# A change to a kernel

A Trainium2 kernel in raw Bass. Each change is traced through the code before it is run; then its result is given, and at the end why.

## The inputs

The reference program's inputs, by name, type and shape:

~~~text
x: float32 [16, 128, 128]
ctx_1024: float32 [16, 128, 128]
g_xattn: float32 [2]
g_ffn: float32 [2]
L0_xattn_w_q: float32 [128, 128]
L0_xattn_b_q: float32 [128]
L0_xattn_w_k: float32 [128, 128]
L0_xattn_b_k: float32 [128]
L0_xattn_w_v: float32 [128, 128]
L0_xattn_b_v: float32 [128]
L0_xattn_w_o: float32 [128, 128]
L0_xattn_b_o: float32 [128]
L0_ffn_gate_w: float32 [128, 64]
L0_ffn_shared_gate_w: float32 [128, 1]
L0_ffn_shared_gate_up_w: float32 [128, 512]
L0_ffn_shared_down_w: float32 [256, 128]
L0_ffn_expert_gate_up_w: float32 [64, 128, 128]
L0_ffn_expert_down_w: float32 [64, 64, 128]
L1_xattn_Wq: float32 [128, 128]
L1_xattn_bq: float32 [128]
L1_xattn_Wk: float32 [128, 128]
L1_xattn_bk: float32 [128]
L1_xattn_Wv: float32 [128, 128]
L1_xattn_bv: float32 [128]
L1_xattn_Wo: float32 [128, 128]
L1_xattn_bo: float32 [128]
L1_ffn_W: float32 [128, 128]
L1_ffn_b: float32 [128]
L1_ffn_V_r: float32 [128, 32]
L1_ffn_C: float32 [128, 32]
~~~

## The kernel

This version passes the check below. Parts that the changes do not touch are left out, as marked.

~~~python
from contextlib import ExitStack
import numpy as np
import concourse.bass as bass
from concourse import mybir
F32 = mybir.dt.float32
F16 = mybir.dt.float16
BF16 = mybir.dt.bfloat16
I32 = mybir.dt.int32
ALU = mybir.AluOpType
ACT = mybir.ActivationFunctionType
AXX = mybir.AxisListType.X
P = 128
NB = 16
D = 128
T = NB * P
HEADS, DH = 16, 8
G = 4
J = 4
SCALE = float(DH) ** -0.5
EXPERTS, TOPK, CAP = 64, 8, 64
FE = 64
FS = 256
SLOTS = EXPERTS * CAP
EG = 16
NG = EXPERTS // EG
DIG = 8
CH = NG * DIG
ROW = 256
EPS = 1e-5
RSQRT_SEED = float(0x5F3759DF)
C_ID, C_TRI, C_QUAD, C_OWN, C_DIG, C_TOK, C_TOK8 = 0, 128, 256, 260, 276, 284, 300
NCONST = 316
# ... lines 33 to 44 left out
def program(nc, x, ctx, consts, wqkvo, bcol, brow, gates, gate_w, sgu, sdown, egu, edown,
            ffn_wt, ffn_vt, ffn_ct, out):
    with ExitStack() as es:
        def sb(name, shape, dt=F32):
            return es.enter_context(nc.sbuf_tensor(name, shape, dt))
        def sem(name):
            return es.enter_context(nc.semaphore(name))
        bank = [es.enter_context(nc.psum_tensor(f"bank{i}", [P, 512], F32)) for i in range(8)]
        table = nc.dram_tensor("token_table", (T + 1, ROW), F32).ap()
        parts = nc.dram_tensor("expert_parts", (T * TOPK, D), F32).ap()
        X = sb("X", [P, NB, D])
        CON = sb("CON", [P, NCONST])
        W = sb("W", [P, 2, 4, D])
        BC = sb("BC", [P, 2, 3])
        NBO = 3 * D
        BIG = sb("BIG", [P, 8192])
        BR = BIG[:, 0:NBO]
# ... lines 62 to 64 left out
        GT = sb("GT", [P, 4])
        TH = sb("TH", [P, 4])
        ones_b = sb("ones_b", [P, P], BF16)
        negid_b = sb("negid_b", [P, P], BF16)
        tri_b = sb("tri_b", [P, P], BF16)
        ones_d = sb("ones_d", [P, G, 32])
        ident = CON[:, C_ID:C_ID + P]
        CXB = sb("CXB", [P, 2, D])
        XN = sb("XN", [P, 2, D])
        XC = sb("XC", [P, 2, 2 * D])
        HL = sb("HL", [P, 2, 2, P], F16)
        SEL = sb("SEL", [P, 2, 2, G, P], F16)
        QS = sb("QS", [P, 512], F16)
        STORE_A = sb("STORE_A", [P, 2048])
        STORE_B = sb("STORE_B", [P, 2048])
        QM = STORE_A[:, :].bitcast(F16).rearrange("p (b g j q) -> p b g j q", b=2, g=G, j=J)
        KS = sb("KS", [P, 2, G, P], F16)
        VM = sb("VM", [P, 2, G, D])
        VM_p = VM[:, :, :, :].rearrange("p b g d -> p b (g d)")
        VM_blocks = [bass.AP(v.tensor, v.offset, [v.ap[0], [32, J], [D + DH, G], [1, DH]]) for v in (VM_p[:, 0, :], VM_p[:, 1, :])]
        NM = sb("NM", [P, G, J], BF16)
        E = STORE_B[:, :].rearrange("p (g n) -> p g n", g=G)
        RD = sb("RD", [P, D])
        CN = sb("CN", [P, 2, D])
        STATS = sb("STATS", [P, 2, 6])
        MV = sb("MV", [P, NB, 2])
        MV_now = sb("MV_now", [P, 2])
        RS3 = sb("RS3", [P, NB, 1])
        RS = RS3[:, :, 0]
        VE = sb("VE", [P, NB])
        NW = sb("NW", [P, 2, NB])
        TB = sb("TB", [P, NB, ROW])
        XNT = sb("XNT", [P, T])
        GW = sb("GW", [P, EXPERTS + 1])
        SGU = sb("SGU", [P, 2 * FS])
        SD = sb("SD", [P, 2, D])
        EGU = sb("EGU", [P, EXPERTS, 2 * FE])
        ED = sb("ED", [P, EXPERTS // 2, D])
        ROUTE = sb("ROUTE", [P, 4, NB, EXPERTS])
        LG = ROUTE[:, 0, :, :]
        LM = sb("LM", [P, NB, EXPERTS])
        MASK = sb("MASK", [P, NB, EXPERTS], BF16)
        POS = ROUTE[:, 1, :, :]
        KEPT = ROUTE[:, 2, :, :]
        HI_D = LM[:, :, :].bitcast(I32)
        LO_D = ROUTE[:, 3, :, :].bitcast(I32)
        TOP = sb("TOP", [P, NB, 8])
        SUMS = sb("SUMS", [P, NB])
        SG = sb("SG", [P, NB])
        HOT = BIG[:, :].bitcast(F16).rearrange("p (w n e s) -> p w n e s", w=2, n=NB, s=DIG)
        GA = BIG[:, :].rearrange("p (c r) -> p c r", r=ROW)
        IDX = sb("IDX", [P, NG, EG, DIG])
        IDF = sb("IDF", [P, CH])
        IDI = sb("IDI", [P, CH], I32)
        OWNP = sb("OWNP", [P, DIG, 2, EG])
        WD = sb("WD", [P, CH, 2])
        DST = sb("DST", [P, CH], I32)
        XG = STORE_A[:, :].rearrange("p (b s n) -> p b s n", b=2, s=DIG)
        TG = sb("TG", [P, 512])
        H1 = sb("H1", [P, 512])
        AH = sb("AH", [P, EG // 2, CAP])
        YT = sb("YT", [P, DIG, EG // 2, 2, DIG])
        YS = ROUTE[:, :, :, :].rearrange("p a n e -> p (a n e)").rearrange("p (c d) -> p c d", d=D)
        TS_ = STORE_B[:, 0:1024].rearrange("p (c n) -> p c n", c=2)
        HS = STORE_B[:, 1024:2048].rearrange("p (c n) -> p c n", c=2)
        SH = sb("SH", [P, 4, D])
        PART = YS[:, :, :].rearrange("p (b k) d -> p b (k d)", b=4)
        ysum = sb("ysum", [P, 2, D])
        ZERO = PART[:, :, :].rearrange("p a b -> p (a b)")
        WF = sb("WF", [P, D])
        FWT = sb("FWT", [P, D])
        FVC = sb("FVC", [32, 2, D])
        zrow = sb("zrow", [1, ROW])
        OT = EGU[:, 0:8, :].rearrange("p (b n) d -> p b n d", b=2)
        ld_con, ld_w, ld_b, ld_moe, ld_ffn = (sem(n) for n in ("ld_con", "ld_w", "ld_b", "ld_moe", "ld_ffn"))
        ld_x = [sem(f"ld_x{m}") for m in range(4)]
        ld_w0, sel_zero, vm_zero, sel_set = sem("ld_w0"), sem("sel_zero"), sem("vm_zero"), sem("sel_set")
        cx_in = [sem("cx_in0"), sem("cx_in1")]
        const_set, dve_set, bias_mm, bias_set = sem("const_set"), sem("dve_set"), sem("bias_mm"), sem("bias_set")
# ... lines 144 to 146 left out
        qk_mm, hi_done, split_done = sem("qk_mm"), sem("hi_done"), sem("split_done")
        qs_mm, q_stacked, q_masked = sem("qs_mm"), sem("q_stacked"), sem("q_masked")
        ks_mm, k_stacked = sem("ks_mm"), sem("k_stacked")
        v_mm, v_done = sem("v_mm"), sem("v_done")
        recip_done, ctx_done, o_mm, x_done, stat_done, mv_done = (
            sem(n) for n in ("recip_done", "ctx_done", "o_mm", "x_done", "stat_done", "mv_done"))
        aggr_done, rs_step, rs_ready = sem("aggr_done"), sem("rs_step"), sem("rs_ready")
        zero_set, zero_st = sem("zero_set"), sem("zero_st")
        m_xn, m_tr, m_xt = sem("m_xn"), sem("m_tr"), sem("m_xt")
        m_lg, m_lgc, m_sub, m_exp, m_step, m_mask = (sem(n) for n in ("m_lg", "m_lgc", "m_sub", "m_exp", "m_step", "m_mask"))
        m_sg = sem("m_sg")
        m_pos, m_hot, m_ids, m_idx = sem("m_pos"), sem("m_hot"), sem("m_ids"), sem("m_idx")
        m_tab, m_tabw = sem("m_tab"), sem("m_tabw")
# ... lines 160 to 171 left out
        parts_z = parts.rearrange("(a r) d -> a (r d)", a=P)
        parts_v = parts.rearrange("(n p k) d -> n p (k d)", p=P, k=TOPK)
        def wait(eng, semaphore, value):
            if isinstance(value, int) and value <= 0:
                return
            eng.wait_ge(semaphore, value)
        def over_batches(eng, layer, step):
            def pair(i, last):
                for p in range(2):
                    step(i, p, NB * layer + 2 * i + p, last)
            pair(0, False)
            with eng.Fori(1, NB // 2 - 1) as i:
                pair(i, False)
            pair(NB // 2 - 1, True)
        block = es.enter_context(nc.Block())
        @block.sync
        def _(sp):
            sp.dma_start(X[:, 0:4, :], x_v[:, 0:4, :]).then_inc(ld_x[0], 16)
            sp.dma_start(CON[:, :], consts).then_inc(ld_con, 16)
            def ctx_tile(i, p, B, last):
                wait(sp, tr_mm, B - 1)
                b = i * 2 + p
                sp.dma_start(CXB[:, p, :], ctx_v[b, :, :]).then_inc(cx_in[p], 16)
            for p in range(2):
                ctx_tile(0, p, p, False)
            for m in range(1, 4):
                sp.dma_start(X[:, 4 * m:4 * m + 4, :], x_v[:, 4 * m:4 * m + 4, :]).then_inc(ld_x[m], 16)
            sp.wait_ge(ld_w, 16)
            sp.wait_ge(ld_ffn, 48)
            sp.wait_ge(ld_b, 32)
            sp.dma_start(GW[:, :], gate_w).then_inc(ld_moe, 16)
            sp.dma_start(SGU[:, :], sgu).then_inc(ld_moe, 16)
            sp.dma_start(SD[:, :, :], sdown.rearrange("(c p) d -> p c d", p=P)).then_inc(ld_moe, 16)
            sp.dma_start(EGU[:, :, :], egu.rearrange("e h f -> h e f")).then_inc(ld_moe, 16)
            sp.dma_start(ED[:, :, :], edown.rearrange("(k u) i h -> (u i) k h", u=2)).then_inc(ld_moe, 16)
            sp.wait_ge(zero_set, 2)
            for n in range(4):
                sp.dma_start(parts_z[:, n * 4096:(n + 1) * 4096], ZERO).then_inc(zero_st, 16)
            sp.dma_start(table[0:1, :], zrow[:, :]).then_inc(zero_st, 16)
            with sp.Fori(1, NB // 2) as i:
                for p in range(2):
                    ctx_tile(i, p, i * 2 + p, False)
            sp.wait_ge(m_tab, 1)
            sp.dma_start(table[1:T + 1, :].rearrange("(n p) r -> p n r", p=P), TB[:, :, :]).then_inc(m_tabw, 16)
            for p in range(2):
                ctx_tile(0, p, NB + p, False)
            sp.wait_ge(y_st, 16 * CH)
            for n in range(NB):
                wait(sp, p_sum, n - 3)
                sp.dma_start(PART[:, n % 4, :], parts_v[n, :, :]).then_inc(p_in[n % 4], 16)
            with sp.Fori(1, NB // 2) as i:
                for p in range(2):
                    ctx_tile(i, p, i * 2 + (NB + p), False)
            for m in range(4):
                sp.wait_ge(f_x, m + 1)
                sp.dma_start(out_v[m], OT[:, m % 2, :, :]).then_inc(f_st[m % 2], 16)
            for s in f_st:
                sp.wait_ge(s, 32)
        @block.gpsimd
        def _(pool):
            pool.memset(ones_b[:, :], 1.0).then_inc(const_set, 1)
            pool.memset(SEL[:, :, :, :, :], 0.0).then_inc(sel_zero, 1)
            pool.memset(VM[:, :, :, :], 0.0).then_inc(vm_zero, 1)
            pool.memset(ones_d[:, :, :], 0.0).then_inc(const_set, 1)
            pool.wait_ge(const_set, 2)
            for g in range(G):
                pool.memset(ones_d[:, g, g * DH:(g + 1) * DH], 1.0).then_inc(const_set, 1)
            pool.memset(B3[:, :], 0.0).then_inc(const_set, 1)
            pool.memset(zrow[:, :], float(T * TOPK)).then_inc(const_set, 1)
            pool.memset(ZERO, 0.0).then_inc(zero_set, 1)
            pool.wait_ge(const_set, 8)
            pool.memset(zrow[:, 0:D + EXPERTS], 0.0).then_inc(zero_set, 1)
            pool.wait_ge(zero_st, 80)
            pool.wait_ge(m_tabw, 16)
            for g in range(NG):
                pool.wait_ge(m_idx, 1)
                for s in range(DIG):
                    c = g * DIG + s
                    pool.indirect_dma_start(GA[:, c, :], None, table[:, :],
                                            bass.IndirectOffsetOnAxis(ap=IDI[:, c:c + 1], axis=0)).then_inc(g_in[g], 16)
            for g in range(NG):
                pool.wait_ge(g_wd, g + 1)
                for s in range(DIG):
                    c = g * DIG + s
                    pool.wait_ge(g_ys, 2 * g + s // 4 + 1)
                    pool.indirect_dma_start(parts[:, :], bass.IndirectOffsetOnAxis(ap=DST[:, c:c + 1], axis=0),
                                            YS[:, c, :], None, bounds_check=T * TOPK - 1,
                                            oob_is_err=False).then_inc(y_st, 16)
        @block.tensor
        def _(pe):
            def output_biases():
                pe.wait_ge(ld_w, 16)
                pe.wait_ge(ld_ffn, 48)
                for layer in range(2):
                    pe.matmul(bank[6][:, layer * D:(layer + 1) * D], BC[:, layer, 2:3].to_broadcast([P, P]),
                              W[:, layer, 3, :], start=True, stop=True)
                pe.matmul(bank[6][:, 2 * D:3 * D], FVC[:, 0, :], FVC[:, 1, :], start=True, stop=True).then_inc(bias_mm, 1)
            def transposes(layer, i, p, B):
                wait(pe, xn_done, B + 1)
                pe.wait_ge(cx_in[p], i * 16 + (NB // 2 * layer + 1) * 16)
                wait(pe, split_done, B)
                wait(pe, x_done, B - 3)
                pe.transpose(bank[7][:, 0:D], XN[:, p, :], ident)
                pe.transpose(bank[7][:, D:2 * D], CXB[:, p, :], ident).then_inc(tr_mm, 1)
            def v_project(layer, p, B):
                pe.matmul(bank[7][:, 0:D], XC[:, p, D:2 * D], W[:, layer, 2, :], start=True, stop=True).then_inc(v_mm, 1)
            def qk_project(layer, p, B):
                wait(pe, xc_done, B + 1)
                for which in range(2):
                    mm = pe.matmul(bank[7][:, (1 + which) * D:(2 + which) * D], W[:, layer, which, :],
                                   XC[:, p, which * D:(which + 1) * D], start=True, stop=True)
                mm.then_inc(qk_mm, 1)
            def stack(which, done):
                for g in range(G):
                    for part in range(2):
                        mm = pe.matmul(bank[4][:, g * P:(g + 1) * P], SEL[:, which, part, g, :], HL[:, which, part, :],
                                       start=(part == 0), stop=(part == 1))
                mm.then_inc(done, 1)
            def q_stack(B):
                wait(pe, split_done, B + 1)
                wait(pe, k_stacked, B)
                stack(0, qs_mm)
            def k_stack(B):
                wait(pe, q_stacked, B + 1)
                stack(1, ks_mm)
            def max_pass(p, g, B):
                if g == 0:
                    wait(pe, q_masked, B + 1)
                    wait(pe, k_stacked, B + 1)
                wait(pe, max_got, B * 4 + (g - 1))
                for j in range(J):
                    mm = pe.matmul(bank[g % 2][:, j * P:(j + 1) * P], QM[:, p, g, j, :], KS[:, p, g, :],
                                   start=True, stop=True)
                mm.then_inc(max_mm, 1)
            def scores(p, g, B):
                wait(pe, exp_done, B * 4 + (g - 1))
                t = bank[2 + g % 2]
                pe.matmul(t[:, :], KS[:, p, g, :], QM[:, p, g, :, :], start=True, stop=False)
                wait(pe, max_got, B * 4 + (g + 1))
                for j in range(J):
                    mm = pe.matmul(t[:, j * P:(j + 1) * P], NM[:, g, j:j + 1].to_broadcast([P, P]), negid_b[:, :],
                                   start=False, stop=(j == J - 1))
                mm.then_inc(score_mm, 1)
            def weighted(p, g, B):
                if g == 0:
                    wait(pe, ctx_done, B - 1)
                    wait(pe, v_done, B + 1)
                wait(pe, exp_done, B * 4 + (g + 1))
                acc = bank[5 + p]
                for j in range(J):
                    pe.matmul(acc[32 * j:32 * j + 32, 0:P], VM[:, p, g, 32 * j:32 * j + 32],
                              E[:, g, j * P:(j + 1) * P], start=(g == 0), stop=(g == G - 1), skip_group_check=True)
                for j in range(J):
                    mm = pe.matmul(acc[32 * j:32 * j + 32, P:2 * P], ones_d[:, g, :], E[:, g, j * P:(j + 1) * P],
                                   start=False, stop=(g == G - 1), skip_group_check=True)
                mm.then_inc(pv_mm, 1)
            def o_project(layer, p, B, read, value):
                wait(pe, ctx_done, B + 1)
                wait(pe, read, value)
                off = layer * D
                pe.matmul(bank[7][:, 0:D], CN[:, p, :], W[:, layer, 3, :], start=True, stop=False)
                pe.matmul(bank[7][:, 0:D], ones_b[:, :], B3[:, off:off + D], start=False, stop=True).then_inc(o_mm, 1)
            def attention(layer):
                B0 = NB * layer
                pe.wait_ge(ld_con, 16)
                transposes(layer, 0, 0, B0)
                if layer == 0:
                    pe.wait_ge(ld_w0, 32)
                else:
                    pe.wait_ge(ld_w, 16)
                qk_project(layer, 0, B0)
                v_project(layer, 0, B0)
                transposes(layer, 0, 1, B0 + 1)
                if layer == 0:
                    pe.wait_ge(sel_set, 1)
                q_stack(B0)
                k_stack(B0)
                qk_project(layer, 1, B0 + 1)
                if layer == 0:
                    pe.wait_ge(const_set, 8)
                    output_biases()
                q_stack(B0 + 1)
                max_pass(0, 0, B0)
                max_pass(0, 1, B0)
                scores(0, 0, B0)
                def step(i, p, B, last):
                    q = 1 - p
                    end = last and p == 1
                    first = isinstance(i, int) and i == 0 and p == 0
                    for g in range(G):
                        if g < 2:
                            max_pass(p, g + 2, B)
                        elif not end:
                            max_pass(q, g - 2, B + 1)
                        if g < 3:
                            scores(p, g + 1, B)
                        elif not end:
                            scores(q, 0, B + 1)
                        if g > 0:
                            weighted(p, g - 1, B)
                        elif not first:
                            weighted(q, G - 1, B - 1)
                        if g == 0 and not last:
                            transposes(layer, i + 1, p, B + 2)
                        if g == 0 and not end:
                            k_stack(B + 1)
                        if g == 1 and not last:
                            qk_project(layer, p, B + 2)
                        if g == 1 and not end:
                            if last:
                                wait(pe, x_done, B - 1)
                            v_project(layer, q, B + 1)
                        if g == 3 and not last:
                            q_stack(B + 2)
                        if g == 3 and not first:
                            if not last:
                                o_project(layer, q, B - 1, split_done, B + 3)
                            elif p == 0:
                                o_project(layer, q, B - 1, v_done, B + 2)
                            else:
                                o_project(layer, q, B - 1, x_done, B - 1)
                        if layer == 0 and first and g == 0:
                            pe.wait_ge(bias_set, 3)
                over_batches(pe, layer, step)
                weighted(1, G - 1, B0 + NB - 1)
                o_project(layer, 1, B0 + NB - 1, x_done, B0 + NB - 1)
            attention(0)
            for m in range(4):
                pe.wait_ge(m_xn, m + 1)
                pe.wait_ge(x_done, NB)
                for n in range(4):
                    mm = pe.transpose(bank[m][:, n * P:(n + 1) * P], TB[:, 4 * m + n, 0:D], ident)
                mm.then_inc(m_tr, 1)
            pe.wait_ge(ld_moe, 80)
            for m in range(4):
                pe.wait_ge(m_xt, m + 1)
# ... lines 408 to 506 left out
            for m in range(4):
                pe.wait_ge(f_xn, m + 1)
                if m >= 2:
                    pe.wait_ge(f_xt, m - 1)
                pe.wait_ge(x_done, 2 * NB)
                for n in range(4):
                    mm = pe.transpose(bank[m % 2][:, n * P:(n + 1) * P], TB[:, 4 * m + n, 0:D], ident)
# ... lines 514 to 525 left out
        def _(act):
            act.dma_start(W[:, 0, :, :], wqkvo[:, 0, :, :]).then_inc(ld_w0, 16)
            act.dma_start(BC[:, :, :], bcol).then_inc(ld_w0, 16)
            act.dma_start(W[:, 1, :, :], wqkvo[:, 1, :, :]).then_inc(ld_w, 16)
            act.dma_start(GT[:, :], gates.rearrange("(a n) -> a n", a=1).to_broadcast([P, 4])).then_inc(ld_b, 16)
            act.dma_start(BR[:, :], brow.rearrange("(a n) -> a n", a=1).to_broadcast([P, NBO])).then_inc(ld_b, 16)
            act.dma_start(FWT[:, :], ffn_wt).then_inc(ld_ffn, 16)
            act.dma_start(FVC[:, 0, :], ffn_vt).then_inc(ld_ffn, 16)
            act.dma_start(FVC[:, 1, :], ffn_ct).then_inc(ld_ffn, 16)
            act.wait_ge(ld_b, 32)
            act.activation(TH[:, :], GT[:, :], ACT.Tanh).then_inc(gates_done, 1)
            def transposed(p, B):
                wait(act, tr_mm, B + 1)
                wait(act, v_mm, B - 1)
                act.activation(XC[:, p, :], bank[7][:, 0:2 * D], ACT.Copy).then_inc(xc_done, 1)
            def values(p, B):
                wait(act, v_mm, B + 1)
                wait(act, pv_mm, B * 4 - 4)
                act.activation(VM_blocks[p], bank[7][:, 0:D].rearrange("p (j g d) -> p j g d", j=J, g=G),
                               ACT.Copy).then_inc(v_done, 1)
            def high_parts(layer, B):
                wait(act, qk_mm, B + 1)
                wait(act, ks_mm, B)
                act.activation(HL[:, 0, 0, :], bank[7][:, D:2 * D], ACT.Identity, bias=BC[:, layer, 0:1])
                act.activation(HL[:, 1, 0, :], bank[7][:, 2 * D:3 * D], ACT.Identity,
                               bias=BC[:, layer, 1:2]).then_inc(hi_done, 1)
            def q_stack_out(B):
                wait(act, qs_mm, B + 1)
                wait(act, q_masked, B)
                act.activation(QS[:, :], bank[4][:, :], ACT.Copy).then_inc(q_stacked, 1)
            def k_stack_out(p, B):
                wait(act, ks_mm, B + 1)
                wait(act, score_mm, B * 4 - 4)
                act.activation(KS[:, p, :, :].rearrange("p g k -> p (g k)"), bank[4][:, :],
                               ACT.Copy).then_inc(k_stacked, 1)
            def exponentials(g, B):
                wait(act, score_mm, B * 4 + (g + 1))
                wait(act, pv_mm, B * 4 + (g - 3))
                act.activation(E[:, g, :], bank[2 + g % 2][:, :], ACT.Exp, scale=SCALE).then_inc(exp_done, 1)
            def attention(layer):
                B0 = NB * layer
                transposed(0, B0)
                if layer == 0:
                    act.wait_ge(vm_zero, 1)
                    act.wait_ge(ld_w0, 32)
                values(0, B0)
                high_parts(layer, B0)
                transposed(1, B0 + 1)
                q_stack_out(B0)
                k_stack_out(0, B0)
                high_parts(layer, B0 + 1)
                exponentials(0, B0)
                def step(i, p, B, last):
                    end = last and p == 1
                    q = 1 - p
                    for g in range(G):
                        if g == 0 and not end:
                            q_stack_out(B + 1)
                        if g < 3:
                            exponentials(g + 1, B)
                        elif not end:
                            exponentials(0, B + 1)
                        if g == 0 and not last:
                            transposed(p, B + 2)
                        if g == 0 and not end:
                            k_stack_out(q, B + 1)
                        if g == 1 and not end:
                            values(q, B + 1)
                        if g == 1 and not last:
                            high_parts(layer, B + 2)
                over_batches(act, layer, step)
# ... lines 597 to 629 left out
            for m in range(4):
                act.wait_ge(f_tr, m + 1)
                act.activation(XNT[:, m * 512:(m + 1) * 512], bank[m % 2][:, :], ACT.Copy).then_inc(f_xt, 1)
        @block.vector
        def _(dve):
            steps_taken = [0]
            def rsqrt_of_variances(lo, hi):
                def link(ins):
                    steps_taken[0] += 1
                    ins.then_inc(rs_step, 1)
                    dve.wait_ge(rs_step, steps_taken[0])
                c = slice(lo, hi)
                link(dve.tensor_scalar(VE[:, c], MV[:, c, 1], EPS, None, ALU.add))
                link(dve.tensor_scalar(RS[:, c].bitcast(I32), VE[:, c].bitcast(I32), -0.5, RSQRT_SEED, ALU.mult, ALU.add))
                for n in range(3):
                    link(dve.tensor_tensor(NW[:, 0, c], RS[:, c], RS[:, c], ALU.mult))
                    link(dve.scalar_tensor_tensor(out=NW[:, 1, c], in0=NW[:, 0, c], scalar=-0.5, in1=VE[:, c],
                                                  op0=ALU.mult, op1=ALU.mult))
                    ins = dve.scalar_tensor_tensor(out=RS[:, c], in0=NW[:, 1, c], scalar=1.5, in1=RS[:, c],
                                                   op0=ALU.add, op1=ALU.mult)
                    if n < 2:
                        link(ins)
                ins.then_inc(rs_ready, 1)
            def normalised(i, p, B):
                wait(dve, tr_mm, B - 1)
                b = i * 2 + p
                dve.tensor_scalar(XN[:, p, :], X[:, b, :], MV[:, b, 0:1], RS3[:, b, :],
                                  ALU.subtract, ALU.mult).then_inc(xn_done, 1)
            for n in range(NB):
                if n % 4 == 0:
                    dve.wait_ge(ld_x[n // 4], 16)
                if n >= 2:
                    dve.wait_ge(mv_done, n - 1)
                dve.bn_stats(STATS[:, n % 2, :], X[:, n, :]).then_inc(stat_done, 1)
                dve.wait_ge(stat_done, n + 1)
                dve.bn_aggr(MV[:, n, :], STATS[:, n % 2, :]).then_inc(mv_done, 1)
                if n == 3:
                    dve.wait_ge(mv_done, 4)
                    rsqrt_of_variances(0, 4)
                    dve.wait_ge(rs_ready, 1)
                    for p in range(2):
                        normalised(0, p, p)
                    dve.wait_ge(ld_con, 16)
                    dve.tensor_scalar(negid_b[:, :], ident, -1.0, None, ALU.mult).then_inc(dve_set, 1)
                    dve.tensor_copy(tri_b[:, :], CON[:, C_TRI:C_TRI + P]).then_inc(dve_set, 1)
                    dve.wait_ge(sel_zero, 1)
                    rows = ident.rearrange("p (j g d) -> p j g d", j=J, g=G)
                    for g in range(G):
                        for part in range(2):
                            for t in range(2):
                                for which, term in ((0, 2 * t + part), (1, 2 * part + t)):
                                    out_rows = SEL[:, which, part, g, :].rearrange("p (j t d) -> p j t d", j=J, t=4)
                                    ins = dve.tensor_copy(out_rows[:, :, term, :], rows[:, :, g, :])
                    ins.then_inc(sel_set, 1)
            dve.wait_ge(mv_done, NB)
            rsqrt_of_variances(4, NB)
            dve.wait_ge(rs_ready, 2)
            def output_biases():
                dve.wait_ge(bias_mm, 1)
                dve.wait_ge(ld_b, 32)
                dve.tensor_tensor(WF[:, :], bank[6][:, 2 * D:3 * D], FWT[:, :], ALU.add).then_inc(bias_set, 1)
                dve.tensor_tensor(BR[:, 0:2 * D], bank[6][:, 0:2 * D], BR[:, 0:2 * D], ALU.add).then_inc(bias_set, 1)
                dve.wait_ge(bias_set, 2)
                dve.tensor_copy(BR_part[:, 0, :], BR[:, :]).then_inc(dve_set, 1)
                dve.wait_ge(dve_set, 3)
                dve.tensor_tensor(BR_rest[:, :], BR[:, :], BR_part[:, 0, :], ALU.subtract).then_inc(dve_set, 1)
                dve.wait_ge(dve_set, 4)
                dve.tensor_copy(BR_part[:, 1, :], BR_rest[:, :]).then_inc(dve_set, 1)
                dve.wait_ge(dve_set, 5)
                dve.tensor_tensor(BR[:, :], BR_rest[:, :], BR_part[:, 1, :], ALU.subtract).then_inc(dve_set, 1)
                dve.wait_ge(dve_set, 6)
                dve.wait_ge(const_set, 8)
                dve.tensor_copy(B3[0:1, 0:NBO], BR_part[0:1, 0, :])
                dve.tensor_copy(B3[32:33, 0:NBO], BR_part[32:33, 1, :])
                dve.tensor_copy(B3[64:65, 0:NBO], BR[64:65, :]).then_inc(bias_set, 1)
            def maxima(g, B):
                wait(dve, max_mm, B * 4 + (g + 1))
                wait(dve, score_mm, B * 4 + (g - 3))
                dve.tensor_reduce(NM[:, g, :], bank[g % 2][:, :].rearrange("p (j k) -> p j k", j=J), AXX,
                                  ALU.max).then_inc(max_got, 1)
            def low_parts(layer, B):
                wait(dve, hi_done, B + 1)
                for which in range(2):
                    ins = dve.scalar_tensor_tensor(out=HL[:, which, 1, :], in0=bank[7][:, (1 + which) * D:(2 + which) * D],
                                                   scalar=BC[:, layer, which:which + 1], in1=HL[:, which, 0, :],
                                                   op0=ALU.add, op1=ALU.subtract)
                ins.then_inc(split_done, 1)
            def q_mask(p, B):
                wait(dve, q_stacked, B + 1)
                wait(dve, score_mm, B * 4 - 4)
                for j in range(J):
                    ins = dve.tensor_scalar(QM[:, p, :, j, :], QS[:, :].rearrange("p (g q) -> p g q", g=G),
                                            CON[:, C_QUAD + j:C_QUAD + j + 1], None, ALU.mult)
                ins.then_inc(q_masked, 1)
            def reciprocals(p, B):
                wait(dve, pv_mm, B * 4 + 4)
                wait(dve, ctx_done, B)
                dve.reciprocal(RD[:, :], bank[5 + p][:, D:2 * D]).then_inc(recip_done, 1)
            def normalise_context(p, B):
                wait(dve, recip_done, B + 1)
                dve.tensor_tensor(CN[:, p, :], bank[5 + p][:, 0:D], RD[:, :], ALU.mult).then_inc(ctx_done, 1)
            def residual(layer, i, p, B):
                wait(dve, o_mm, B + 1)
                b = i * 2 + p
                dve.scalar_tensor_tensor(out=X[:, b, :], in0=bank[7][:, 0:D], scalar=TH[:, layer:layer + 1],
                                         in1=X[:, b, :], op0=ALU.mult, op1=ALU.add).then_inc(x_done, 1)
            def before_statistics(layer, B):
                wait(dve, x_done, B + 1)
                wait(dve, mv_done, B + (NB + NB * layer - 1))
            def before_mean_variance(layer, B):
                wait(dve, stat_done, B + (NB + NB * layer + 1))
                wait(dve, mv_done, B + (NB + NB * layer))
            def statistics(layer, i, p, B):
                dve.bn_stats(STATS[:, p, :], X[:, i * 2 + p, :]).then_inc(stat_done, 1)
            def mean_variance(layer, i, p, B):
                dve.bn_aggr(MV_now[:, :], STATS[:, p, :]).then_inc(aggr_done, 1)
            def keep_mean_variance(layer, i, p, B):
                wait(dve, aggr_done, B + 1)
                dve.tensor_copy(MV[:, i * 2 + p, :], MV_now[:, :]).then_inc(mv_done, 1)
            def attention(layer):
                B0 = NB * layer
                if layer > 0:
                    for p in range(2):
                        normalised(0, p, B0 + p)
                low_parts(layer, B0)
                q_mask(0, B0)
                low_parts(layer, B0 + 1)
                if layer == 0:
                    output_biases()
                maxima(0, B0)
                maxima(1, B0)
                def step(i, p, B, last):
                    q = 1 - p
                    end = last and p == 1
                    first = isinstance(i, int) and i == 0
                    one_back = i - 1 if p == 0 else i
                    alone = first and p == 0
                    for g in range(G):
                        if g == 0 and not last:
                            normalised(i + 1, p, B + 2)
                        if g == 3 and not alone:
                            residual(layer, one_back, q, B - 1)
                            before_statistics(layer, B - 1)
                        if g == 1 and not first:
                            before_mean_variance(layer, B - 2)
                        if g < 2:
                            maxima(g + 2, B)
                        elif not end:
                            maxima(g - 2, B + 1)
                        if g == 0 and not end:
                            q_mask(q, B + 1)
                        if g == 1 and not first:
                            mean_variance(layer, i - 1, p, B - 2)
                        if g == 1 and not alone:
                            reciprocals(q, B - 1)
                        if g == 1 and not first:
                            keep_mean_variance(layer, i - 1, p, B - 2)
                        if g == 1 and not alone:
                            normalise_context(q, B - 1)
                        if g == 2 and not last:
                            low_parts(layer, B + 2)
                        if g == 3 and not alone:
                            statistics(layer, one_back, q, B - 1)
                over_batches(dve, layer, step)
                n = NB // 2 - 1
                B1 = B0 + NB - 1
                reciprocals(1, B1)
                normalise_context(1, B1)
                for p in range(2):
                    if p == 1:
                        residual(layer, n, p, B1 - 1 + p)
                        before_statistics(layer, B1 - 1 + p)
                        statistics(layer, n, p, B1 - 1 + p)
                    before_mean_variance(layer, B1 - 1 + p)
                    mean_variance(layer, n, p, B1 - 1 + p)
                    keep_mean_variance(layer, n, p, B1 - 1 + p)
                dve.wait_ge(mv_done, NB * (2 * layer + 2))
            attention(0)
            rsqrt_of_variances(0, NB)
            dve.wait_ge(rs_ready, 3)
            for t in range(NB):
                ins = dve.tensor_scalar(TB[:, t, 0:D], X[:, t, :], MV[:, t, 0:1], RS[:, t:t + 1], ALU.subtract, ALU.mult)
                if t % 4 == 3:
                    ins.then_inc(m_xn, 1)
            step_n = [0]
            def link(ins):
                step_n[0] += 1
                ins.then_inc(m_step, 1)
                dve.wait_ge(m_step, step_n[0])
            for m in range(4):
                dve.wait_ge(m_lg, m + 1)
                v = bank[4 + m][:, 0:260].rearrange("p (n e) -> p n e", n=4)
                dve.tensor_copy(SG[:, 4 * m:4 * m + 4], v[:, :, EXPERTS])
                dve.tensor_copy(LG[:, 4 * m:4 * m + 4, :], v[:, :, 0:EXPERTS]).then_inc(m_lgc, 1)
            dve.wait_ge(m_lgc, 4)
            for t in range(NB):
# ... lines 826 to 882 left out
            for m in range(4):
# ... lines 884 to 900 left out
                dve.scalar_tensor_tensor(out=X[:, 4 * m:4 * m + 4, :], in0=SH[:, :, :], scalar=TH[:, 2:3],
                                         in1=X[:, 4 * m:4 * m + 4, :], op0=ALU.mult, op1=ALU.add).then_inc(h_x, 1)
            for g in range(NG):
                dve.wait_ge(g_in[g], 16 * DIG)
# ... lines 905 to 910 left out
                dve.scalar_tensor_tensor(out=H1[:, :], in0=TG[:, :], scalar=1.0, in1=bank[2][:, :],
                                         op0=ALU.add, op1=ALU.mult).then_inc(g_h1, 1)
                dve.wait_ge(g_h1, g + 1)
                if g > 0:
                    dve.wait_ge(g_dn, g)
                dve.tensor_tensor(AH[:, :, :].rearrange("p k n -> p (k n)"), H1[:, :], bank[3][:, :],
                                  ALU.mult).then_inc(g_act, 1)
                for h in range(2):
                    dve.wait_ge(g_bk, 2 * g + h + 1)
                    c = g * DIG + 4 * h
                    dve.tensor_tensor(YS[:, c:c + 4, :], bank[6 + h][:, :].rearrange("p (s d) -> p s d", s=4),
                                      WD[:, c:c + 4, 0:1].to_broadcast([P, 4, D]), ALU.mult).then_inc(g_ys, 1)
            for n in range(NB):
                dve.wait_ge(p_in[n % 4], 16 * (n // 4 + 1))
                dve.tensor_reduce(ysum[:, n % 2, :], PART[:, n % 4, :].rearrange("p (k d) -> p d k", k=TOPK), AXX,
                                  ALU.add).then_inc(p_sum, 1)
                dve.wait_ge(p_sum, n + 1)
                dve.scalar_tensor_tensor(out=X[:, n, :], in0=ysum[:, n % 2, :], scalar=TH[:, 2:3], in1=X[:, n, :],
                                         op0=ALU.mult, op1=ALU.add).then_inc(p_x, 1)
                dve.wait_ge(p_x, n + 1)
                dve.bn_stats(STATS[:, n % 2, :], X[:, n, :]).then_inc(stat_done, 1)
                dve.wait_ge(stat_done, 2 * NB + n + 1)
                dve.bn_aggr(MV[:, n, :], STATS[:, n % 2, :]).then_inc(mv_done, 1)
            dve.wait_ge(mv_done, 3 * NB)
            rsqrt_of_variances(0, NB)
            dve.wait_ge(rs_ready, 4)
            attention(1)
            rsqrt_of_variances(0, NB)
            dve.wait_ge(rs_ready, 5)
            for t in range(NB):
                ins = dve.tensor_scalar(TB[:, t, 0:D], X[:, t, :], MV[:, t, 0:1], RS[:, t:t + 1], ALU.subtract, ALU.mult)
                if t % 4 == 3:
                    ins.then_inc(f_xn, 1)
            for m in range(4):
                dve.wait_ge(f_mm, m + 1)
                if m >= 2:
                    dve.wait_ge(f_st[m % 2], 16)
                dve.scalar_tensor_tensor(out=OT[:, m % 2, :, :].rearrange("p n d -> p (n d)"), in0=bank[2 + m % 2][:, :],
                                         scalar=TH[:, 3:4], in1=X[:, 4 * m:4 * m + 4, :].rearrange("p n d -> p (n d)"),
                                         op0=ALU.mult, op1=ALU.add).then_inc(f_x, 1)
def kernel(x, ctx_1024, g_xattn, g_ffn, L0_xattn_w_q, L0_xattn_b_q, L0_xattn_w_k, L0_xattn_b_k, L0_xattn_w_v,
           L0_xattn_b_v, L0_xattn_w_o, L0_xattn_b_o, L0_ffn_gate_w, L0_ffn_shared_gate_w, L0_ffn_shared_gate_up_w,
# ... lines 953 to 981 left out
    for name, v in data.items():
        v = np.ascontiguousarray(v)
        arrays[f"in_{name}"] = v
        aps[name] = nc.dram_tensor(f"in_{name}", v.shape, mybir.dt.from_np(v.dtype), kind="ExternalInput").ap()
    out = nc.dram_tensor("out_0", (T, D), F32, kind="ExternalOutput").ap()
# ... lines 987 to 990 left out
~~~

## The check

Each version is built for the chip and then run in the instruction-level simulator with its race detector on. The run must end, and the outputs must be finite and agree with the reference within bounds. A version can fail by a data race, a semaphore race, a deadlock, NaN or inf, wrong values, a read of memory that it has not written, or a refusal by the build. The simulator fills memory that was never written with NaN and refuses most reads of bytes that still belong to an earlier tile.

## Change 1, to the kernel above

~~~diff
--- before.py
+++ after.py
@@ -150,7 +150,7 @@
         v_mm, v_done = sem("v_mm"), sem("v_done")
         recip_done, ctx_done, o_mm, x_done, stat_done, mv_done = (
             sem(n) for n in ("recip_done", "ctx_done", "o_mm", "x_done", "stat_done", "mv_done"))
-        aggr_done, rs_step, rs_ready = sem("aggr_done"), sem("rs_step"), sem("rs_ready")
+        aggr_done, rs_step = sem("aggr_done"), sem("rs_step")
         zero_set, zero_st = sem("zero_set"), sem("zero_st")
         m_xn, m_tr, m_xt = sem("m_xn"), sem("m_tr"), sem("m_xt")
         m_lg, m_lgc, m_sub, m_exp, m_step, m_mask = (sem(n) for n in ("m_lg", "m_lgc", "m_sub", "m_exp", "m_step", "m_mask"))
@@ -196,18 +196,6 @@
                 ctx_tile(0, p, p, False)
             for m in range(1, 4):
                 sp.dma_start(X[:, 4 * m:4 * m + 4, :], x_v[:, 4 * m:4 * m + 4, :]).then_inc(ld_x[m], 16)
-            sp.wait_ge(ld_w, 16)
-            sp.wait_ge(ld_ffn, 48)
-            sp.wait_ge(ld_b, 32)
-            sp.dma_start(GW[:, :], gate_w).then_inc(ld_moe, 16)
-            sp.dma_start(SGU[:, :], sgu).then_inc(ld_moe, 16)
-            sp.dma_start(SD[:, :, :], sdown.rearrange("(c p) d -> p c d", p=P)).then_inc(ld_moe, 16)
-            sp.dma_start(EGU[:, :, :], egu.rearrange("e h f -> h e f")).then_inc(ld_moe, 16)
-            sp.dma_start(ED[:, :, :], edown.rearrange("(k u) i h -> (u i) k h", u=2)).then_inc(ld_moe, 16)
-            sp.wait_ge(zero_set, 2)
-            for n in range(4):
-                sp.dma_start(parts_z[:, n * 4096:(n + 1) * 4096], ZERO).then_inc(zero_st, 16)
-            sp.dma_start(table[0:1, :], zrow[:, :]).then_inc(zero_st, 16)
             with sp.Fori(1, NB // 2) as i:
                 for p in range(2):
                     ctx_tile(i, p, i * 2 + p, False)
@@ -349,7 +337,6 @@
                 qk_project(layer, 1, B0 + 1)
                 if layer == 0:
                     pe.wait_ge(const_set, 8)
-                    output_biases()
                 q_stack(B0 + 1)
                 max_pass(0, 0, B0)
                 max_pass(0, 1, B0)
@@ -359,6 +346,8 @@
                     end = last and p == 1
                     first = isinstance(i, int) and i == 0 and p == 0
                     for g in range(G):
+                        if layer == 0 and isinstance(i, int) and B == 1 and g == 1:
+                            pe.wait_ge(bias_set, 3)
                         if g < 2:
                             max_pass(p, g + 2, B)
                         elif not end:
@@ -367,6 +356,13 @@
                             scores(p, g + 1, B)
                         elif not end:
                             scores(q, 0, B + 1)
+                        if g == 3 and not first:
+                            if not last:
+                                o_project(layer, q, B - 1, split_done, B + 3)
+                            elif p == 0:
+                                o_project(layer, q, B - 1, v_done, B + 2)
+                            else:
+                                o_project(layer, q, B - 1, x_done, B - 1)
                         if g > 0:
                             weighted(p, g - 1, B)
                         elif not first:
@@ -383,15 +379,8 @@
                             v_project(layer, q, B + 1)
                         if g == 3 and not last:
                             q_stack(B + 2)
-                        if g == 3 and not first:
-                            if not last:
-                                o_project(layer, q, B - 1, split_done, B + 3)
-                            elif p == 0:
-                                o_project(layer, q, B - 1, v_done, B + 2)
-                            else:
-                                o_project(layer, q, B - 1, x_done, B - 1)
-                        if layer == 0 and first and g == 0:
-                            pe.wait_ge(bias_set, 3)
+                        if layer == 0 and first and g == 3:
+                            output_biases()
                 over_batches(pe, layer, step)
                 weighted(1, G - 1, B0 + NB - 1)
                 o_project(layer, 1, B0 + NB - 1, x_done, B0 + NB - 1)
@@ -534,6 +523,16 @@
             act.dma_start(FVC[:, 1, :], ffn_ct).then_inc(ld_ffn, 16)
             act.wait_ge(ld_b, 32)
             act.activation(TH[:, :], GT[:, :], ACT.Tanh).then_inc(gates_done, 1)
+            def later_loads():
+                act.dma_start(GW[:, :], gate_w).then_inc(ld_moe, 16)
+                act.dma_start(SGU[:, :], sgu).then_inc(ld_moe, 16)
+                act.dma_start(SD[:, :, :], sdown.rearrange("(c p) d -> p c d", p=P)).then_inc(ld_moe, 16)
+                act.dma_start(EGU[:, :, :], egu.rearrange("e h f -> h e f")).then_inc(ld_moe, 16)
+                act.dma_start(ED[:, :, :], edown.rearrange("(k u) i h -> (u i) k h", u=2)).then_inc(ld_moe, 16)
+                act.wait_ge(zero_set, 2)
+                for n in range(4):
+                    act.dma_start(parts_z[:, n * 4096:(n + 1) * 4096], ZERO).then_inc(zero_st, 16)
+                act.dma_start(table[0:1, :], zrow[:, :]).then_inc(zero_st, 16)
             def transposed(p, B):
                 wait(act, tr_mm, B + 1)
                 wait(act, v_mm, B - 1)
@@ -575,6 +574,8 @@
                 k_stack_out(0, B0)
                 high_parts(layer, B0 + 1)
                 exponentials(0, B0)
+                if layer == 0:
+                    later_loads()
                 def step(i, p, B, last):
                     end = last and p == 1
                     q = 1 - p
@@ -633,57 +634,54 @@
         @block.vector
         def _(dve):
             steps_taken = [0]
-            def rsqrt_of_variances(lo, hi):
-                def link(ins):
-                    steps_taken[0] += 1
-                    ins.then_inc(rs_step, 1)
-                    dve.wait_ge(rs_step, steps_taken[0])
-                c = slice(lo, hi)
+            def link(ins):
+                steps_taken[0] += 1
+                ins.then_inc(rs_step, 1)
+                dve.wait_ge(rs_step, steps_taken[0])
+            def rsqrt_seed(c):
                 link(dve.tensor_scalar(VE[:, c], MV[:, c, 1], EPS, None, ALU.add))
                 link(dve.tensor_scalar(RS[:, c].bitcast(I32), VE[:, c].bitcast(I32), -0.5, RSQRT_SEED, ALU.mult, ALU.add))
+            def newton_step(c):
+                link(dve.tensor_tensor(NW[:, 0, c], RS[:, c], RS[:, c], ALU.mult))
+                link(dve.scalar_tensor_tensor(out=NW[:, 1, c], in0=NW[:, 0, c], scalar=-0.5, in1=VE[:, c],
+                                              op0=ALU.mult, op1=ALU.mult))
+                link(dve.scalar_tensor_tensor(out=RS[:, c], in0=NW[:, 1, c], scalar=1.5, in1=RS[:, c],
+                                              op0=ALU.add, op1=ALU.mult))
+            def rsqrt_of_variances(lo, hi):
+                rsqrt_seed(slice(lo, hi))
                 for n in range(3):
-                    link(dve.tensor_tensor(NW[:, 0, c], RS[:, c], RS[:, c], ALU.mult))
-                    link(dve.scalar_tensor_tensor(out=NW[:, 1, c], in0=NW[:, 0, c], scalar=-0.5, in1=VE[:, c],
-                                                  op0=ALU.mult, op1=ALU.mult))
-                    ins = dve.scalar_tensor_tensor(out=RS[:, c], in0=NW[:, 1, c], scalar=1.5, in1=RS[:, c],
-                                                   op0=ALU.add, op1=ALU.mult)
-                    if n < 2:
-                        link(ins)
-                ins.then_inc(rs_ready, 1)
+                    newton_step(slice(lo, hi))
             def normalised(i, p, B):
                 wait(dve, tr_mm, B - 1)
                 b = i * 2 + p
                 dve.tensor_scalar(XN[:, p, :], X[:, b, :], MV[:, b, 0:1], RS3[:, b, :],
                                   ALU.subtract, ALU.mult).then_inc(xn_done, 1)
-            for n in range(NB):
-                if n % 4 == 0:
-                    dve.wait_ge(ld_x[n // 4], 16)
-                if n >= 2:
-                    dve.wait_ge(mv_done, n - 1)
-                dve.bn_stats(STATS[:, n % 2, :], X[:, n, :]).then_inc(stat_done, 1)
-                dve.wait_ge(stat_done, n + 1)
-                dve.bn_aggr(MV[:, n, :], STATS[:, n % 2, :]).then_inc(mv_done, 1)
-                if n == 3:
-                    dve.wait_ge(mv_done, 4)
-                    rsqrt_of_variances(0, 4)
-                    dve.wait_ge(rs_ready, 1)
-                    for p in range(2):
-                        normalised(0, p, p)
-                    dve.wait_ge(ld_con, 16)
-                    dve.tensor_scalar(negid_b[:, :], ident, -1.0, None, ALU.mult).then_inc(dve_set, 1)
-                    dve.tensor_copy(tri_b[:, :], CON[:, C_TRI:C_TRI + P]).then_inc(dve_set, 1)
-                    dve.wait_ge(sel_zero, 1)
-                    rows = ident.rearrange("p (j g d) -> p j g d", j=J, g=G)
-                    for g in range(G):
-                        for part in range(2):
-                            for t in range(2):
-                                for which, term in ((0, 2 * t + part), (1, 2 * part + t)):
-                                    out_rows = SEL[:, which, part, g, :].rearrange("p (j t d) -> p j t d", j=J, t=4)
-                                    ins = dve.tensor_copy(out_rows[:, :, term, :], rows[:, :, g, :])
-                    ins.then_inc(sel_set, 1)
-            dve.wait_ge(mv_done, NB)
-            rsqrt_of_variances(4, NB)
-            dve.wait_ge(rs_ready, 2)
+            def input_statistics(lo, hi):
+                for n in range(lo, hi + 1):
+                    if n < hi:
+                        if n >= 2:
+                            dve.wait_ge(mv_done, n - 1)
+                        dve.bn_stats(STATS[:, n % 2, :], X[:, n, :]).then_inc(stat_done, 1)
+                    if n > lo:
+                        dve.wait_ge(stat_done, n)
+                        dve.bn_aggr(MV[:, n - 1, :], STATS[:, (n - 1) % 2, :]).then_inc(mv_done, 1)
+            dve.wait_ge(ld_x[0], 16)
+            input_statistics(0, 4)
+            dve.wait_ge(mv_done, 4)
+            rsqrt_of_variances(0, 4)
+            for p in range(2):
+                normalised(0, p, p)
+            dve.wait_ge(ld_con, 16)
+            dve.tensor_scalar(negid_b[:, :], ident, -1.0, None, ALU.mult).then_inc(dve_set, 1)
+            dve.tensor_copy(tri_b[:, :], CON[:, C_TRI:C_TRI + P]).then_inc(dve_set, 1)
+            dve.wait_ge(sel_zero, 1)
+            rows = ident.rearrange("p (j g d) -> p g j d", j=J, g=G)
+            for part in range(2):
+                for t in range(2):
+                    for which, term in ((0, 2 * t + part), (1, 2 * part + t)):
+                        out_rows = SEL[:, which, part, :, :].rearrange("p g (j t d) -> p g j t d", j=J, t=4)
+                        ins = dve.tensor_copy(out_rows[:, :, :, term, :], rows)
+            ins.then_inc(sel_set, 1)
             def output_biases():
                 dve.wait_ge(bias_mm, 1)
                 dve.wait_ge(ld_b, 32)
@@ -754,8 +752,6 @@
                 low_parts(layer, B0)
                 q_mask(0, B0)
                 low_parts(layer, B0 + 1)
-                if layer == 0:
-                    output_biases()
                 maxima(0, B0)
                 maxima(1, B0)
                 def step(i, p, B, last):
@@ -767,9 +763,8 @@
                     for g in range(G):
                         if g == 0 and not last:
                             normalised(i + 1, p, B + 2)
-                        if g == 3 and not alone:
-                            residual(layer, one_back, q, B - 1)
-                            before_statistics(layer, B - 1)
+                        if g == 0 and not first:
+                            before_statistics(layer, B - 2)
                         if g == 1 and not first:
                             before_mean_variance(layer, B - 2)
                         if g < 2:
@@ -788,8 +783,22 @@
                             normalise_context(q, B - 1)
                         if g == 2 and not last:
                             low_parts(layer, B + 2)
+                        if g == 0 and not first:
+                            statistics(layer, i - 1, p, B - 2)
                         if g == 3 and not alone:
-                            statistics(layer, one_back, q, B - 1)
+                            residual(layer, one_back, q, B - 1)
+                        if layer == 0 and alone:
+                            if g < 3:
+                                dve.wait_ge(ld_x[g + 1], 16)
+                                input_statistics(4 * g + 4, 4 * g + 8)
+                            else:
+                                output_biases()
+                        elif layer == 0 and first:
+                            if g == 0:
+                                dve.wait_ge(mv_done, NB)
+                                rsqrt_seed(slice(4, NB))
+                            else:
+                                newton_step(slice(4, NB))
                 over_batches(dve, layer, step)
                 n = NB // 2 - 1
                 B1 = B0 + NB - 1
@@ -798,15 +807,14 @@
                 for p in range(2):
                     if p == 1:
                         residual(layer, n, p, B1 - 1 + p)
-                        before_statistics(layer, B1 - 1 + p)
-                        statistics(layer, n, p, B1 - 1 + p)
+                    before_statistics(layer, B1 - 1 + p)
+                    statistics(layer, n, p, B1 - 1 + p)
                     before_mean_variance(layer, B1 - 1 + p)
                     mean_variance(layer, n, p, B1 - 1 + p)
                     keep_mean_variance(layer, n, p, B1 - 1 + p)
                 dve.wait_ge(mv_done, NB * (2 * layer + 2))
             attention(0)
             rsqrt_of_variances(0, NB)
-            dve.wait_ge(rs_ready, 3)
             for t in range(NB):
                 ins = dve.tensor_scalar(TB[:, t, 0:D], X[:, t, :], MV[:, t, 0:1], RS[:, t:t + 1], ALU.subtract, ALU.mult)
                 if t % 4 == 3:
@@ -933,10 +941,8 @@
                 dve.bn_aggr(MV[:, n, :], STATS[:, n % 2, :]).then_inc(mv_done, 1)
             dve.wait_ge(mv_done, 3 * NB)
             rsqrt_of_variances(0, NB)
-            dve.wait_ge(rs_ready, 4)
             attention(1)
             rsqrt_of_variances(0, NB)
-            dve.wait_ge(rs_ready, 5)
             for t in range(NB):
                 ins = dve.tensor_scalar(TB[:, t, 0:D], X[:, t, :], MV[:, t, 0:1], RS[:, t:t + 1], ALU.subtract, ALU.mult)
                 if t % 4 == 3:
~~~

### Trace

1. Hunks in order.
- Semaphore `rs_ready` goes.
- SP loses three waits, the five `ld_moe` loads, the `zero_set` wait and the five `zero_st` stores.
- PE: `output_biases()` (bank 6) moves from the prologue to batch 0, g=3. The `bias_set` wait moves from batch 0, g=0 to batch 1, g=1. `o_project` (bank 7) moves ahead of `weighted` in g=3.
- ACT: `later_loads()` takes over the SP loads and stores, after `exponentials(0, B0)` of layer 0.
- DVE: `link` becomes a function of the whole block, and rsqrt splits into `rsqrt_seed` and `newton_step`. Input statistics go into chunks, and SEL copies merge over g.
- DVE loop: `before_statistics` and `statistics` move to g=0 of two batches later, and `residual` moves to the end of g=3. Chunks, biases and Newton steps join batches 0 and 1. The tail and three `rs_ready` waits change.

2. `rs_ready`: was it a needed fence? Its waits had values 1 to 5, and the diff deletes all five. The last instruction of `newton_step` now goes through `link`, which ends in `dve.wait_ge(rs_step, steps_taken[0])`. So `normalised` reads RS after the write lands.

3. Name capture. `link` is now a local of the DVE block, and later the same block has `def link(ins):` with `m_step`. `newton_step` looks the name up at call time, so the calls before `attention(1)` and after it use the second one. That one increments `m_step` and waits for `step_n[0]`, which is incremented in the same call. Each instruction is still waited for, with a count that matches its semaphore. The extra 11 increments per call come after the routing steps, so an earlier at-least wait cannot be harmed. The substitution is harmless.

4. Input statistics, lo=0, hi=4. n=0 and n=1 issue bn_stats; n=1 then aggregates 0 after stat_done 1. n=2 waits mv_done 1 before overwriting STATS[0], which aggregate 0 read. n=4 only aggregates 3 after stat_done 4. Chunk 4..8: n=4 waits mv_done 3 (aggregate 2 read slot 0), and n=8 aggregates 7 after stat_done 8. The last chunk ends at mv_done 16. Each chunk has its own `dve.wait_ge(ld_x[g + 1], 16)`, so X blocks 4..15 are loaded first.

5. Is RS ready for blocks 4 and later? Batches 0 and 1 call `normalised(1, p, B + 2)`: blocks 2 and 3, covered by the opening `rsqrt_of_variances(0, 4)`. Batch 1 runs the seed at g=0 after mv_done 16, then Newton steps at g=1, 2, 3: three, as before. Block 4 is first read at batch 2, g=0. The writes cover RS[4:16], disjoint from the RS[3] read in batch 1.

6. SEL copies. The output view is p, g, j, d with one term; the input is ident as p, g, j, d. For fixed g this gives the old `rows[:, :, g, :]` into the same term. The operand has a partition dim and three free dims, which fits the 4-D start-and-step layout that the Trainium skill's SBUF page describes. Eight copies on one engine end in `sel_set`, which PE awaits.

7. Biases, PE side. At batch 0, g=3, PE has finished issuing `q_stack(2)`, which needs split_done 3. DVE gives that in `low_parts(0, 2)` at g=2, before its own bias wait. PE then writes bank 6. Does `weighted` of batch 1 overwrite bank 6 before DVE reads it? Its first call is in batch 1, g=1, after `pe.wait_ge(bias_set, 3)` at the head of that g. Batch 0 uses bank 5 only. The first `o_project` that reads B3 is at batch 1, g=3, behind the same wait.

8. Can that wait hang? DVE reaches `output_biases()` after `maxima(1, 1)`, whose max_mm 6 comes from PE batch 0, g=3, ahead of the bias matmuls. PE in batch 1, g=0 needs max_got 6, given before DVE waits. `transposes` for batch 3 needs xn_done 4, which DVE issues after biases that depend only on PE instructions already issued. dve_set counts are 2 from negid and tri, then 3 to 6 in `output_biases`. No cycle.

9. `o_project` earlier, batch B, g=3. It overwrites bank 7 columns 0:128. Their last reader is `values` of B+1, which ACT runs before `high_parts` of B+2; split_done B+3 implies that hi_done. ctx_done B comes from DVE at g=1, after pv_mm 4B, issued in PE g=0. The moved call needs nothing from `weighted(p, 2, B)`. In the last pair, batch 14 waits v_done 16 and batch 15 waits x_done 14, from the residual of 13 in step 14.

10. Residual and bank 7. Residual B-1 waits o_mm B after maxima(1, B+1), whose matmuls precede `o_project` on PE. PE `transposes` for B+3 in step B+1 waits x_done B, which is exactly that residual. Bank 7 is not rewritten during its read.

11. Moved statistics. Batch 2, g=0: x_done 1 and mv_done 15, then bn_stats of block 0 to STATS[0], last read by aggregate 14. At g=1, stat_done 17 and mv_done 16 guard the aggregate. Batch 9: statistics of block 7 wait mv_done 22, so block 5's aggregate, which read STATS[1], is done. Batch 15 handles block 13; the tail does 14, then residual and statistics of 15. mv_done ends at 32. Layer 1 starts at B=16 with mv_done 47 of 48 and ends at 64. Each block is processed once.

12. `later_loads`. ld_moe gets 5 × 16 = 80 and zero_st 5 × 16 = 80, matching the waits. All are plain DMAs, legal on the ACT queue. `zero_set` 2 needs only Pool work (const_set 8 is Pool's own), so ACT cannot hang there. The removed ld_w and ld_ffn waits guarded none of the five destinations, and PE still waits for them in its own `output_biases`.

13. ZERO shares bytes with ROUTE, so DVE's first LG copy must follow the zero stores' reads. Among printed lines only Pool waits `zero_st`, and SP's later ctx loads gave no order either: the Trainium skill's DMA page says completion is not FIFO per issuing engine. So moving queue removes no completion order. Any wait between those reads and m_lg would be in the partly left-out PE code; `zero_st` keeps its full count. This stays the residual uncertainty.

14. Scalars and gates: TH is written by ACT before `transposed`, so residual's chain through o_mm follows it. BC is read after hi_done, after ACT's ld_w0 wait.

15. Weighing: no certain fault appears. The riskiest new access is the bias write and read in bank 6 beside batch 1's accumulation, closed by `pe.wait_ge(bias_set, 3)` at batch 1, g=1. The ZERO reads on the new queue are the chief remaining doubt. The forecast is a pass.

Verdict before the run: it passes the check (chance of passing: 84 in 100).

### Result

The version failed with a data race.

~~~text
RaceCondition: Single-core race (core 0)
WRITE(ROUTE) without proper synchronization with prior op READ(ROUTE) that updates zero_st to 64, but this WRITE only waited on zero_st >= 0. The prior op is SDMA packets on HWDGE queue of Activation (qActDynamicHW) engines 0,1,2,3,4,5,6,7,8,9,10,11,12,13,14,15 (#16 on engine 0).
Prior Instruction I-2601 : ACT DMACopy out=[dt.float32@expert_parts_set+12288:[[16384, 128], [1, 4096]]] in=[dt.float32@ROUTE_set:[[4096, 128], [1, 4096]]] queue=qActDynamicHW mode=Copy oob_is_err=True cce_op=AluOpType.bypass single_packet=False ant_dge_precooked=True  update:S[zero_st]+=16
Current Instruction I-3661 : DVE TensorCopy out=[dt.float32@ROUTE_set:[[4096, 128], [1, 256]]] in=[dt.float32@bank4_set:[[512, 128], [65, 4], [1, 64]]]  update:S[m_lgc]++1
~~~

## Trying a fix

The message sets DVE's first `LG` copy, `bank4` into `ROUTE`, against the read by the fourth zero store (`expert_parts` offset 12288). That store raises `zero_st` to 64; the copy knows of 0. `ZERO` and `LG` are both views of `ROUTE`. Step 13 wrongly denied the old order: within one ring, a later packet's write follows an earlier packet's read. SP's later `ctx_tile` loads followed the stores over the same 16 engines, so PE's `cx_in` waits carried those reads through `m_lg` to DVE. Moving the stores into `later_loads` put them on ACT's queue, with no later ACT load printed for DVE to inherit from. DVE must wait for completion before its first `ROUTE` write: 80, because at 64 the fifth store's increments could fill the count. Pool already waits for 80.

~~~diff
--- before.py
+++ after.py
@@ -825,4 +825,5 @@
                 ins.then_inc(m_step, 1)
                 dve.wait_ge(m_step, step_n[0])
+            dve.wait_ge(zero_st, 80)
             for m in range(4):
                 dve.wait_ge(m_lg, m + 1)
~~~

Five DMAs of 16 give exactly 80, so the wait covers all four reads of `ZERO` before any `LG` write. ACT issues them after `zero_set` reaches 2, which depends only on Pool, so no cycle arises. The later `YS` and `PART` writes follow the same wait or Pool's. The remaining risk is a second fault in the routing part or in layer 1, where `newton_step` uses the later `link`; the printed counts there agree, so a pass is expected. Chance of passing: 90 in 100.

The patched version passed the check.

The pass confirms that `dve.wait_ge(zero_st, 80)` closes the reported race and that nothing behind it fails the check; it was not run on a chip. The patch cures the fault and keeps every move of the change. The wait also covers the `zrow` store, which does not read `ROUTE`, but the shared count requires it. The same wait on PE, after `pe.wait_ge(ld_moe, 80)`, would likewise reach DVE through `m_lg`. The lines that raise `m_lg` are left out, so this path, like that of the old order, is inferred from DVE's wait for `m_lg` before it copies `bank[4 + m]`.

## Why change 1 failed

The deciding rule is that a write over a DMA's source must be ordered after that DMA's read. The Trainium skill's DMA page says that, within one queue of one DMA engine, a later descriptor's completion guarantees that an earlier one has finished reading. Before the change, the later loads on SP's queue gave the needed order in this way. A chip is exposed too: a late store would put logits into `expert_parts`. In the code the steps of all sixteen batches of layer 0 lie between the stores and the copy, but that alone is no order.

The trace in hindsight. Step 13 went wrong. It found the pair, then closed it with "So moving queue removes no completion order", citing that completion is not FIFO per issuing engine. That page's counterexample is a later DMA on one engine against an earlier one on 16. The shapes were not checked: `ZERO` and `CXB[:, p, :]` both span 128 partitions, so the same 16 engines serve both on SP.

The step also left the matter to unseen PE code and called it "residual uncertainty". Step 15 then forecast a pass in spite of it. The printed text gave enough to press on: among printed lines `zero_st` is waited for by Pool alone, and the `LG` copies wait for `m_lg`. Step 12 checked the counts and the removed `ld_w` and `ld_ffn` waits, but not what the old queue position ordered.

To carry over. When DMAs move to another issuing queue, list later DMAs on the old queue whose full count implied that the moved ones had finished reading (on at least the same engines). Then check that each write over the moved DMAs' sources is still ordered after their reads, for instance by a wait on their own semaphore or on a later DMA of the new queue that covers those engines.
